# A change to a kernel

A Trainium2 kernel in raw Bass. Each change is traced through the code before it is run; then its result is given, and at the end why.

## The inputs

From the reference program:

~~~python
kernel_name = 'mk_lm_tower_d1_tok_ids1024_r4_4e2a29'
~~~

The reference program's inputs, by name, type and shape:

~~~text
x: int32 [4, 512]
L0_tok_weight: float32 [256, 50257]
L0_tok_bias: float32 [256]
L0_attn_x_r: float32 [1, 1, 256]
L0_attn_x_w: float32 [1, 1, 256]
L0_attn_x_k: float32 [1, 1, 256]
L0_attn_x_v: float32 [1, 1, 256]
L0_attn_x_a: float32 [1, 1, 256]
L0_attn_x_g: float32 [1, 1, 256]
L0_attn_w0: float32 [1, 1, 256]
L0_attn_w1: float32 [256, 64]
L0_attn_w2: float32 [64, 256]
L0_attn_a0: float32 [1, 1, 256]
L0_attn_a1: float32 [256, 64]
L0_attn_a2: float32 [64, 256]
L0_attn_v0: float32 [1, 1, 256]
L0_attn_v1: float32 [256, 32]
L0_attn_v2: float32 [32, 256]
L0_attn_g1: float32 [256, 128]
L0_attn_g2: float32 [128, 256]
L0_attn_k_k: float32 [1, 1, 256]
L0_attn_k_a: float32 [1, 1, 256]
L0_attn_r_k: float32 [4, 64]
L0_attn_Wr: float32 [256, 256]
L0_attn_Wk: float32 [256, 256]
L0_attn_Wv: float32 [256, 256]
L0_attn_Wo: float32 [256, 256]
L0_attn_ln_w: float32 [256]
L0_attn_ln_b: float32 [256]
L0_ffn_w_red: float32 [256, 16]
L0_ffn_wg: float32 [8, 16]
L0_ffn_W1: float32 [8, 256, 512]
L0_ffn_b1: float32 [8, 512]
L0_ffn_W2: float32 [8, 512, 256]
L0_ffn_b2: float32 [8, 256]
~~~

## The kernel

This version passes the check below. Parts that the changes do not touch are left out, as marked.

~~~python
from contextlib import ExitStack
import concourse.bass as bass
from concourse import mybir
F32 = mybir.dt.float32
U32 = mybir.dt.uint32
ALU = mybir.AluOpType
ACT = mybir.ActivationFunctionType
AX = mybir.AxisListType
B, T, C = 4, 512, 256
H, HS = 4, 64
L = 32
TILES = T // L
CH = 4
SLABS = TILES // CH
BLK = CH * B
NT = BLK * L
UN = 2 * CH * 2
E, HID, G = 8, 512, 16
HC = HID // 128
DECAY = -0.6065306597126334
LN_EPS, GN_EPS = 1e-5, 0.00064
VECS = ["x_r", "x_w", "x_k", "x_v", "x_a", "x_g", "w0", "a0", "v0", "k_k", "k_a", "r_k", "ln_w", "ln_b"]
CONSTS = [("ident", 128), ("ones_bd", 128), ("mean_bd", 128), ("strict_bd", 128), ("upto", L), ("pairs", L),
          ("eye", L), ("low", 4 * L), ("half", 2), ("iota", E)]
def build(nc, table, tokens, tok_bias, cvec, consts, W, w1, w2, a1, a2, v1, v2, g1, g2, w_red, wg, W1, b1, W2, b2, out):
    ctx = ExitStack()
    with ctx:
        def sem(name):
            return ctx.enter_context(nc.semaphore(name))
        at = [0]
        WORDS = 52000
        arena = ctx.enter_context(nc.sbuf_tensor("arena", [128, WORDS], F32))
        def carve(*dims):
            n = 1
            for d in dims:
                n *= d
            flat = arena[:, at[0]:at[0] + n]
            at[0] += n
            assert at[0] <= WORDS, at[0]
            if len(dims) == 1:
                return flat
            names = "abcdef"[:len(dims)]
            return flat.rearrange(f"p ({' '.join(names)}) -> p {' '.join(names)}",
                                  **{k: d for k, d in zip(names[:-1], dims[:-1])})
        res = carve(TILES, C)
        cst = {}
# ... lines 47 to 54 left out
        eps_ln = carve(1)
        eps_gn = carve(1)
        ids = carve(TILES).bitcast(U32)
        ident = cst["ident"]
        shared = at[0]
        bias_rows = carve(C)
        w_sb = {k: carve(2, C) for k in "rkvo"}
        w1_sb, a1_sb, v1_sb, g1_sb = carve(2, 64), carve(2, 64), carve(2, 32), carve(2, 128)
        w2_sb, a2_sb, v2_sb, g2_sb = carve(C), carve(C), carve(C), carve(C)
        xT = carve(2, CH + 1, B * L)
        def over(start, *dims):
            keep = at[0]
            at[0] = start
            buf = carve(*dims)
            at[0] = keep
            return buf
# ... lines 71 to 109 left out
        xn2 = carve(TILES, C)
        xT2 = carve(2, TILES * 128)
        red = carve(TILES * 128)
        logits, ex, onehot, picked = carve(TILES, E), carve(TILES, E), carve(TILES, E), carve(TILES, E)
        top, topf = carve(TILES, E), carve(TILES, E)
        topi = carve(TILES, E).bitcast(U32)
        esum, score = carve(TILES), carve(TILES)
        pickedT = carve(TILES * 128)
        wred_sb = carve(2, G)
        wg_sb, wgn, wgsq, wgT = carve(G), carve(G), carve(G), carve(E)
        wgs = carve(2)
        b1_sb = carve(E, HC)
        b2_sb = carve(C)
        W1_sb = [carve(2, HID) for _ in range(2)]
        W2_sb = [carve(HC, C) for _ in range(2)]
        hT = [carve(HC, NT) for _ in range(2)]
        ps = ctx.enter_context(nc.psum_tensor("ps", [128, 8, 512], F32))
        names = """consts_in weights_in ids_in rows_in ffn_in wexp_in0 wexp_in1 biased stats1_ok mom1_ok sd1_ok zeroed rstd1_ok
        xn_ok xT_ps xT_carry xT_ok xx_ok mix_ok  k_ps r_ps v_ps lv_ps lw_ps vg_ps la_ps w_ps lg_ps a_ps g_ps
        k_ok r_ok v_ok lv_ok lw_ok vg_ok la_ok w_ok lg_ok a_ok g_ok
        kk_ok sq_ok nrm_ps nrm_ok nmax_ok ninv_ok kkn_ok scan_ok prod_ok invp_ok t1_ok k2_ok rkr_ok rt_ps rtv_ok
        vd_ok vs_ok v2_ok vbd_ok ar_ok abd_ok bn_ok bbd_ok kbd_ok m_ps tok_ps tok_ok vcmp_ok
        masks_ok u0_ok x_ps x_ok t_ps t_ok u_ok ubd_ok
        w_ps_c w_ok_c sa_ps sa_ok sabd_ok s_ps y_ps s_sum s_ok sbd_ok yT_ok mean_ps yd_ok ysq_ok var_ps ysd_ok
        yinv_ok yz1 yz2 yz3 z_ok o_ps slab_ok
        stats2_ok mom2_ok sd2_ok rstd2_ok xn2_ok xT2_ps xT2_ok red_ps red_ok wgsq_ok wgsum_ok wgsd_ok wgmax_ok wginv_ok wgn_ok
        wgT_ps wgT_ok lg2_ps lg2_ok topv_ok topi_ok topf_ok onehot_ok dif_ok exp_ok esum_ok score_ok picked_ok
        pT_ps pT_ok b2_ps b2_ok h_ps h_ok o2_ps o2_ok  out_done""".split()
        s = {n: sem(n) for n in names}
        block = ctx.enter_context(nc.Block())
        def unit(p, c, b):
            return (p * CH + c) * 2 + b // 2
        @block.sync
        def _(sp):
            at_c = 0
            for name, width in CONSTS:
                sp.dma_start(cst[name], consts[:, at_c:at_c + width]).then_inc(s["consts_in"], 16)
                at_c += width
            sp.dma_start(cv, cvec[:, :]).then_inc(s["consts_in"], 16)
            sp.dma_start(bias_rows, tok_bias[:, :]).then_inc(s["consts_in"], 16)
            for n, key in enumerate("rkvo"):
                sp.dma_start(w_sb[key], W[n]).then_inc(s["weights_in"], 16)
            for dst, src in ((w1_sb, w1), (a1_sb, a1), (v1_sb, v1), (g1_sb, g1)):
                sp.dma_start(dst, src[:, :, :]).then_inc(s["weights_in"], 16)
            for dst, src, rows in ((w2_sb, w2, 64), (a2_sb, a2, 64), (v2_sb, v2, 32), (g2_sb, g2, 128)):
                sp.dma_start(dst[0:rows, :], src[:, :]).then_inc(s["weights_in"], 16)
            sp.wait_ge(s["slab_ok"], SLABS + 1)
            sp.dma_start(wred_sb, w_red[:, :, :]).then_inc(s["ffn_in"], 16)
            sp.dma_start(wg_sb[0:E, :], wg[:, :]).then_inc(s["ffn_in"], 16)
            sp.dma_start(b1_sb, b1[:, :, :]).then_inc(s["ffn_in"], 16)
            sp.dma_start(b2_sb[0:E, :], b2[:, :]).then_inc(s["ffn_in"], 16)
            for e in range(E):
                if e >= 2:
                    sp.wait_ge(s["o2_ps"], (e - 1) * TILES)
                sp.dma_start(W1_sb[e % 2], W1[e]).then_inc(s[f"wexp_in{e % 2}"], 16)
                sp.dma_start(W2_sb[e % 2], W2[e]).then_inc(s[f"wexp_in{e % 2}"], 16)
            for t in range(TILES):
                sp.wait_ge(s["o2_ok"], (E - 1) * TILES + t + 1)
                sp.dma_start(out[t], res[:, t, :]).then_inc(s["out_done"], 16)
            sp.wait_ge(s["out_done"], 16 * TILES)
        @block.gpsimd
        def _(pool):
            pool.dma_start(ids, tokens[:, :]).then_inc(s["ids_in"], 16)
            pool.wait_ge(s["ids_in"], 16)
            for t in range(TILES):
                pool.indirect_dma_start(out=res[:, t, :], out_offset=None, in_=table[:, :],
                                        in_offset=bass.IndirectOffsetOnAxis(ap=ids[:, t:t + 1], axis=0)
                                        ).then_inc(s["rows_in"], 16)
            with pool.Fori(0, SLABS) as i:
                n = i + 1
                pool.wait_ge(s["v_ok"], n)
                pool.wait_ge(s["slab_ok"], n)
                nc.gpsimd.tensor_tensor(v2nd, v, v, ALU.subtract).then_inc(s["vd_ok"], 1)
                pool.wait_ge(s["vd_ok"], n)
                pool.wait_ge(s["vg_ok"], n)
                nc.gpsimd.tensor_tensor(v2nd, v2nd, vgate, ALU.mult).then_inc(s["vs_ok"], 1)
                pool.wait_ge(s["vs_ok"], n)
                nc.gpsimd.tensor_tensor(v2nd, v2nd, v, ALU.add).then_inc(s["v2_ok"], 1)
        @block.scalar
        def _(act):
            act.wait_ge(s["mom1_ok"], 1)
            nc.scalar.activation(stdev, moments[:, :, 1], ACT.Sqrt, bias=eps_ln).then_inc(s["sd1_ok"], 1)
            act.wait_ge(s["zeroed"], 1)
            act.wait_ge(s["consts_in"], 16 * (len(CONSTS) + 2))
            with act.Fori(0, SLABS) as i:
                n = i + 1
                act.wait_ge(s["xT_ps"], n)
                nc.scalar.copy(xT[:, :, 0, :], xT[:, :, CH, :]).then_inc(s["xT_carry"], 1)
                act.wait_ge(s["xT_carry"], n)
                nc.scalar.copy(xT[:, :, 1:CH + 1, :], ps[:, 0:2, :].rearrange("p a (c t) -> p a c t", c=CH)).then_inc(s["xT_ok"], 1)
# ... lines 200 to 209 left out
                def sigmoid2(dst, bank, bias, ready, done):
                    act.wait_ge(s[ready], n)
                    nc.scalar.activation(dst[:, 0, :], ps[:, bank, :], ACT.Sigmoid, bias=vec[bias][:, 0:1])
                    nc.scalar.activation(dst[:, 1, :], ps[:, bank + 1, :], ACT.Sigmoid, bias=vec[bias][:, 1:2]).then_inc(s[done], 1)
# ... lines 214 to 272 left out
            act.wait_ge(s["wgsum_ok"], 1)
            nc.scalar.activation(wgs[0:E, 1:2], wgs[0:E, 0:1], ACT.Sqrt).then_inc(s["wgsd_ok"], 1)
            for t in range(0, TILES, CH):
                act.wait_ge(s["xT2_ps"], t // CH + 1)
                nc.scalar.copy(xT2[:, :, t * 128:(t + CH) * 128], ps[:, 0:2, :]).then_inc(s["xT2_ok"], 1)
            for t in range(SLABS):
                act.wait_ge(s["red_ps"], t + 1)
                nc.scalar.copy(red[0:G, t * NT:(t + 1) * NT], ps[0:G, 2 + t % 2, :]).then_inc(s["red_ok"], 1)
            act.wait_ge(s["dif_ok"], 1)
            nc.scalar.activation(ex, ex, ACT.Exp).then_inc(s["exp_ok"], 1)
            for e in range(E):
                for sl in range(SLABS):
                    g = e * SLABS + sl
                    if g >= 2:
                        act.wait_ge(s["o2_ps"], CH * (g - 1))
                    for m in range(HC):
                        act.wait_ge(s["h_ps"], g * HC + m + 1)
                        nc.scalar.activation(hT[g % 2][:, m, :], ps[:, m % 4, :], ACT.Gelu,
                                             bias=b1_sb[:, e, m:m + 1]).then_inc(s["h_ok"], 1)
        @block.vector
        def _(dve):
            V = nc.vector
            V.memset(eps_ln, LN_EPS)
            V.memset(eps_gn, GN_EPS).then_inc(s["slab_ok"], 1)
            V.memset(scan_keep, 1.0)
            V.memset(state, 0.0)
# ... lines 299 to 301 left out
            for buf in (a_bd, b_bd, k_bd, v_bd, u_bd):
                last = V.memset(buf, 0.0)
            last.then_inc(s["zeroed"], 1)
            dve.wait_ge(s["zeroed"], 1)
            V.memset(scan_keep.rearrange("p (b t) -> p b t", t=L)[:, :, 0:1], 0.0).then_inc(s["zeroed"], 1)
# ... lines 307 to 310 left out
                V.tensor_tensor(res[:, t, :], res[:, t, :], bias_rows, ALU.add).then_inc(s["biased"], 1)
# ... lines 312 to 321 left out
            with dve.Fori(0, SLABS) as i:
# ... lines 323 to 395 left out
                def per_unit(mask):
                    return mask.unsqueeze(1).broadcast_to([128, UN, L])
# ... lines 398 to 405 left out
                V.tensor_tensor(u_c, u_c, per_unit(cst["eye"]), ALU.add).then_inc(s["u_ok"], 1)
# ... lines 407 to 444 left out
                dve.wait_ge(s["yz2"], n)
                V.tensor_tensor(yd, yd, rtv, ALU.add).then_inc(s["yz3"], 1)
                dve.wait_ge(s["yz3"], n)
                V.tensor_tensor(tmp, yd, gate, ALU.mult).then_inc(s["z_ok"], 1)
                dve.wait_ge(s["o_ps"], n)
                rows = res[:, bass.ds(i * CH, CH), :].rearrange("p t c -> p (t c)")
                V.tensor_tensor(rows, ps[:, 4:6, :].rearrange("p a x -> p (a x)"), rows, ALU.add).then_inc(s["slab_ok"], 1)
            dve.wait_ge(s["slab_ok"], SLABS + 1)
            for t in range(TILES):
                V.bn_stats(stats[:, t, :], res[:, t, :]).then_inc(s["stats2_ok"], 1)
            for t in range(TILES):
                dve.wait_ge(s["stats2_ok"], t + 1)
                last = V.bn_aggr(moments[:, t, :], stats[:, t, :])
            last.then_inc(s["mom2_ok"], 1)
            dve.wait_ge(s["ffn_in"], 64)
            V.tensor_tensor(wgsq[0:E, :], wg_sb[0:E, :], wg_sb[0:E, :], ALU.mult).then_inc(s["wgsq_ok"], 1)
            dve.wait_ge(s["wgsq_ok"], 1)
            V.reduce_sum(wgs[0:E, 0:1], wgsq[0:E, :], axis=AX.X).then_inc(s["wgsum_ok"], 1)
            dve.wait_ge(s["sd2_ok"], 1)
            V.reciprocal(rstd, stdev).then_inc(s["rstd2_ok"], 1)
            dve.wait_ge(s["rstd2_ok"], 1)
            for t in range(TILES):
                V.tensor_scalar(xn2[:, t, :], res[:, t, :], moments[:, t, 0:1], rstd[:, t:t + 1],
                                ALU.subtract, ALU.mult).then_inc(s["xn2_ok"], 1)
            dve.wait_ge(s["wgsd_ok"], 1)
            V.tensor_scalar(wgs[0:E, 1:2], wgs[0:E, 1:2], 1e-4, None, ALU.max).then_inc(s["wgmax_ok"], 1)
            dve.wait_ge(s["wgmax_ok"], 1)
            V.reciprocal(wgs[0:E, 0:1], wgs[0:E, 1:2]).then_inc(s["wginv_ok"], 1)
            dve.wait_ge(s["wginv_ok"], 1)
            V.tensor_scalar(wgn[0:E, :], wg_sb[0:E, :], wgs[0:E, 0:1], None, ALU.mult).then_inc(s["wgn_ok"], 1)
            dve.wait_ge(s["wgT_ps"], 1)
            V.tensor_copy(wgT[0:G, :], ps[0:G, 4, 0:E]).then_inc(s["wgT_ok"], 1)
            dve.wait_ge(s["lg2_ps"], 1)
            V.tensor_copy(logits, ps[:, 5, 0:TILES * E].rearrange("p (t e) -> p t e", e=E)).then_inc(s["lg2_ok"], 1)
            dve.wait_ge(s["lg2_ok"], 1)
            for t in range(TILES):
                V.max(top[:, t, :], logits[:, t, :]).then_inc(s["topv_ok"], 1)
            for t in range(TILES):
                dve.wait_ge(s["topv_ok"], t + 1)
                last = V.max_index(topi[:, t, :], top[:, t, :], logits[:, t, :])
            last.then_inc(s["topi_ok"], 1)
            V.tensor_tensor(ex, logits, top[:, :, 0:1].broadcast_to([128, TILES, E]), ALU.subtract).then_inc(s["dif_ok"], 1)
            dve.wait_ge(s["topi_ok"], 1)
            V.tensor_copy(topf[:, :, 0:1], topi[:, :, 0:1]).then_inc(s["topf_ok"], 1)
            dve.wait_ge(s["topf_ok"], 1)
            V.tensor_tensor(onehot, cst["iota"].unsqueeze(1).broadcast_to([128, TILES, E]),
                            topf[:, :, 0:1].broadcast_to([128, TILES, E]), ALU.is_equal).then_inc(s["onehot_ok"], 1)
            dve.wait_ge(s["exp_ok"], 1)
            V.reduce_sum(esum, ex, axis=AX.X).then_inc(s["esum_ok"], 1)
            dve.wait_ge(s["esum_ok"], 1)
            V.reciprocal(score, esum).then_inc(s["score_ok"], 1)
            dve.wait_ge(s["score_ok"], 1)
            dve.wait_ge(s["onehot_ok"], 1)
            V.tensor_tensor(picked, onehot, score.unsqueeze(2).broadcast_to([128, TILES, E]), ALU.mult).then_inc(s["picked_ok"], 1)
            dve.wait_ge(s["picked_ok"], 1)
            for t in range(0, TILES, CH):
                dve.wait_ge(s["pT_ps"], t // CH + 1)
                V.tensor_copy(pickedT[0:E, t * 128:(t + CH) * 128], ps[0:E, 6, :]).then_inc(s["pT_ok"], 1)
            for t in range(TILES):
                dve.wait_ge(s["b2_ps"], t + 1)
                V.tensor_tensor(res[:, t, :], ps[:, 4 + t % 2, 0:C], res[:, t, :], ALU.add).then_inc(s["b2_ok"], 1)
            for e in range(E):
                for t in range(TILES):
                    g = e * TILES + t
                    dve.wait_ge(s["o2_ps"], g + 1)
                    if e == 0:
                        dve.wait_ge(s["b2_ok"], t + 1)
                    else:
                        dve.wait_ge(s["o2_ok"], g - TILES + 1)
                    V.scalar_tensor_tensor(out=res[:, t, :], in0=ps[:, 4 + g % 4, 0:C], scalar=picked[:, t, e:e + 1],
                                           in1=res[:, t, :], op0=ALU.mult, op1=ALU.add).then_inc(s["o2_ok"], 1)
        @block.tensor
        def _(pe):
            mm = nc.tensor.matmul
            pe.wait_ge(s["consts_in"], 16 * (len(CONSTS) + 2))
            pe.wait_ge(s["weights_in"], 16 * 12)
            pe.wait_ge(s["zeroed"], 1)
            with pe.Fori(0, SLABS) as i:
                n = i + 1
# ... lines 524 to 528 left out
                def full(w, src, bank):
                    for m in range(2):
                        for kt in range(2):
                            last = mm(ps[:, bank + m, :], w[:, kt, m * 128:(m + 1) * 128], src[:, kt, :], start=kt == 0, stop=kt == 1)
                    return last
                def down(w, src, bank, rows):
                    for kt in range(2):
                        last = mm(ps[0:rows, bank, :], w[:, kt, :], src[:, kt, :], start=kt == 0, stop=kt == 1)
                    return last
                def up(w, src, bank, rows):
                    for m in range(2):
                        last = mm(ps[:, bank + m, :], w[0:rows, m * 128:(m + 1) * 128], src[0:rows, :], start=True, stop=True)
                    return last
# ... lines 542 to 668 left out
                last.then_inc(s["o_ps"], 1)
            pe.wait_ge(s["slab_ok"], SLABS + 1)
            for t in range(0, TILES, CH):
                pe.wait_ge(s["xn2_ok"], t + CH)
                if t:
                    pe.wait_ge(s["xT2_ok"], t // CH)
                for p in range(2):
                    for c in range(CH):
                        last = nc.tensor.transpose(ps[:, p, c * 128:(c + 1) * 128], xn2[:, t + c, p * 128:(p + 1) * 128], ident)
                last.then_inc(s["xT2_ps"], 1)
            pe.wait_ge(s["ffn_in"], 64)
            for t in range(SLABS):
                pe.wait_ge(s["xT2_ok"], t + 1)
                if t >= 2:
                    pe.wait_ge(s["red_ok"], t - 1)
                for p in range(2):
                    last = mm(ps[0:G, 2 + t % 2, :], wred_sb[:, p, :], xT2[:, p, t * NT:(t + 1) * NT], start=p == 0, stop=p == 1)
                last.then_inc(s["red_ps"], 1)
            pe.wait_ge(s["wgn_ok"], 1)
            nc.tensor.transpose(ps[0:G, 4, 0:E], wgn[0:E, :], ident[0:E, 0:E]).then_inc(s["wgT_ps"], 1)
            pe.wait_ge(s["wgT_ok"], 1)
            pe.wait_ge(s["red_ok"], SLABS)
            for t in range(TILES):
                last = mm(ps[:, 5, t * E:(t + 1) * E], red[0:G, t * 128:(t + 1) * 128], wgT[0:G, :], start=True, stop=True)
            last.then_inc(s["lg2_ps"], 1)
            pe.wait_ge(s["picked_ok"], 1)
            for t in range(0, TILES, CH):
                if t:
                    pe.wait_ge(s["pT_ok"], t // CH)
                for c in range(CH):
                    last = nc.tensor.transpose(ps[0:E, 6, c * 128:(c + 1) * 128], picked[:, t + c, :], ident)
                last.then_inc(s["pT_ps"], 1)
            for t in range(TILES):
                pe.wait_ge(s["pT_ok"], t // CH + 1)
                if t >= 2:
                    pe.wait_ge(s["b2_ok"], t - 1)
                mm(ps[:, 4 + t % 2, 0:C], pickedT[0:E, t * 128:(t + 1) * 128], b2_sb[0:E, :], start=True, stop=True).then_inc(s["b2_ps"], 1)
            pe.wait_ge(s["b2_ok"], TILES)
            GROUPS = E * SLABS
            def hidden(g):
                e, sl = g // SLABS, g % SLABS
                if sl == 0:
                    pe.wait_ge(s[f"wexp_in{e % 2}"], 32 * (e // 2 + 1))
                for m in range(HC):
                    if g:
                        pe.wait_ge(s["h_ok"], (g - 1) * HC + m + 1)
                    for kt in range(2):
                        last = mm(ps[:, m, :], W1_sb[e % 2][:, kt, m * 128:(m + 1) * 128], xT2[:, kt, sl * NT:(sl + 1) * NT],
                                  start=kt == 0, stop=kt == 1)
                    last.then_inc(s["h_ps"], 1)
            def project(g):
                e, sl = g // SLABS, g % SLABS
                pe.wait_ge(s["h_ok"], (g + 1) * HC)
                for c in range(CH):
                    t = g * CH + c
                    if t >= 4:
                        pe.wait_ge(s["o2_ok"], t - 3)
                    for m in range(HC):
                        last = mm(ps[:, 4 + t % 4, 0:C], hT[g % 2][:, m, c * 128:(c + 1) * 128], W2_sb[e % 2][:, m, :],
                                  start=m == 0, stop=m == HC - 1)
                    last.then_inc(s["o2_ps"], 1)
            hidden(0)
            for g in range(1, GROUPS):
                hidden(g)
                project(g - 1)
            project(GROUPS - 1)
def kernel(**inputs):
    import numpy as np
    import concourse.bacc as bacc
    from concourse.bass_utils import run_bass_kernel_spmd
    a = {name: np.asarray(value) for name, value in inputs.items()}
    P = "L0_attn_"
    def two(w):
        return np.ascontiguousarray(w.reshape(2, 128, -1).transpose(1, 0, 2))
    row = np.arange(128)
    t = row % L
    col = np.arange(L)
    f = np.float32
    bd64 = (row[:, None] // 64 == row[None, :] // 64).astype(f)
    strict = (t[:, None] < col[None, :]).astype(f)
    low = [((t[:, None] // w == col[None, :] // w) & (t[:, None] % w >= w // 2) & (col[None, :] % w < w // 2)).astype(f)
           for w in (4, 8, 16, 32)]
    made = {
        "ident": np.eye(128, dtype=f), "ones_bd": bd64, "mean_bd": bd64 / f(HS),
        "strict_bd": ((row[:, None] // L == row[None, :] // L) & (t[:, None] < row[None, :] % L)).astype(f),
        "upto": (t[:, None] <= col[None, :]).astype(f),
        "pairs": strict * (t[:, None] // 2 == col[None, :] // 2).astype(f),
        "eye": (t[:, None] == col[None, :]).astype(f),
        "low": np.concatenate(low, axis=1),
        "half": (row[:, None] // L % 2 == np.arange(2)[None, :]).astype(f),
        "iota": np.broadcast_to(np.arange(E, dtype=f), (128, E)),
    }
    arrays = {
        "table": np.ascontiguousarray(a["L0_tok_weight"].T),
        "tokens": np.ascontiguousarray(a["x"].reshape(B, TILES, L).transpose(0, 2, 1).reshape(128, TILES)).view(np.uint32),
        "tok_bias": np.ascontiguousarray(np.broadcast_to(a["L0_tok_bias"], (128, C))),
        "cvec": np.ascontiguousarray(np.concatenate([a[P + v].reshape(2, 128).T for v in VECS], axis=1)),
        "consts": np.ascontiguousarray(np.concatenate([made[name] for name, _ in CONSTS], axis=1)),
        "W": np.stack([two(a[P + "W" + c]) for c in "rkvo"]),
        "w1": two(a[P + "w1"]), "w2": a[P + "w2"], "a1": two(a[P + "a1"]), "a2": a[P + "a2"],
        "v1": two(a[P + "v1"]), "v2": a[P + "v2"], "g1": two(a[P + "g1"]), "g2": a[P + "g2"],
        "w_red": two(a["L0_ffn_w_red"]), "wg": a["L0_ffn_wg"],
        "W1": np.ascontiguousarray(a["L0_ffn_W1"].reshape(E, 2, 128, HID).transpose(0, 2, 1, 3)),
        "b1": np.ascontiguousarray(a["L0_ffn_b1"].reshape(E, HC, 128).transpose(2, 0, 1)),
        "W2": np.ascontiguousarray(a["L0_ffn_W2"].reshape(E, HC, 128, C).transpose(0, 2, 1, 3)),
        "b2": a["L0_ffn_b2"],
    }
    arrays = {name: np.ascontiguousarray(value) for name, value in arrays.items()}
    nc = bacc.Bacc("TRN2", target_bir_lowering=False, num_devices=1)
    args = [nc.dram_tensor(name, value.shape, mybir.dt.from_np(value.dtype), kind="ExternalInput").ap()
            for name, value in arrays.items()]
    args.append(nc.dram_tensor("out", (TILES, 128, C), F32, kind="ExternalOutput").ap())
    build(nc, *args)
    got = run_bass_kernel_spmd(nc, [arrays], core_ids=[0]).results[0]["out"]
    return np.ascontiguousarray(np.asarray(got).reshape(TILES, B, L, C).transpose(1, 0, 2, 3).reshape(B, T, C))
~~~

## The check

Each version is built for the chip and then run in the instruction-level simulator with its race detector on. The run must end, and the outputs must be finite and agree with the reference within bounds. A version can fail by a data race, a semaphore race, a deadlock, NaN or inf, wrong values, a read of memory that it has not written, or a refusal by the build. The simulator fills memory that was never written with NaN and refuses most reads of bytes that still belong to an earlier tile.

## Change 1, to the kernel above

~~~diff
--- before.py
+++ after.py
@@ -17,12 +17,17 @@
 UN = 2 * CH * 2
 E, HID, G = 8, 512, 16
 HC = HID // 128
+ROUTE = """wgsq wgmax wginv lg2 topi topf count scan_t more start tiles end base passed start2 place place2 place3 owner owner2 esum""".split()
+SORTED = TILES + E
 DECAY = -0.6065306597126334
 LN_EPS, GN_EPS = 1e-5, 0.00064
 VECS = ["x_r", "x_w", "x_k", "x_v", "x_a", "x_g", "w0", "a0", "v0", "k_k", "k_a", "r_k", "ln_w", "ln_b"]
 CONSTS = [("ident", 128), ("ones_bd", 128), ("mean_bd", 128), ("strict_bd", 128), ("upto", L), ("pairs", L),
-          ("eye", L), ("low", 4 * L), ("half", 2), ("iota", E)]
-def build(nc, table, tokens, tok_bias, cvec, consts, W, w1, w2, a1, a2, v1, v2, g1, g2, w_red, wg, W1, b1, W2, b2, out):
+          ("eye", L), ("low", 4 * L), ("half", 2), ("iota", E),
+          ("before", 128), ("tile_rows", TILES), ("tile_no", SORTED)]
+def after(step):
+    return ROUTE.index(step) + 1
+def build(nc, table, tokens, tok_bias, cvec, consts, W, w1, w2, a1, a2, v1, v2, g1, g2, w_red, wg, W1, b1, W2, b2, sorted_x, sorted_o, out):
     ctx = ExitStack()
     with ctx:
         def sem(name):
@@ -55,6 +60,7 @@
         eps_ln = carve(1)
         eps_gn = carve(1)
         ids = carve(TILES).bitcast(U32)
+        zero_row = carve(C)
         ident = cst["ident"]
         shared = at[0]
         bias_rows = carve(C)
@@ -118,13 +124,27 @@
         wred_sb = carve(2, G)
         wg_sb, wgn, wgsq, wgT = carve(G), carve(G), carve(G), carve(E)
         wgs = carve(2)
-        b1_sb = carve(E, HC)
         b2_sb = carve(C)
-        W1_sb = [carve(2, HID) for _ in range(2)]
-        W2_sb = [carve(HC, C) for _ in range(2)]
-        hT = [carve(HC, NT) for _ in range(2)]
+        W1_sb = carve(E * 2 * HID)
+        W2_sb = carve(E * HC * C)
+        b1_sb = carve(E * HID)
+        ones_sb = carve(128)
+        keep_e = carve(E * TILES)
+        count, upto_t, start_t = carve(E, TILES), carve(E, TILES), carve(E, TILES)
+        more, tiles_e, end_e, base_e = carve(E, TILES), carve(E), carve(E), carve(E)
+        place_e, place_f = carve(TILES, E), carve(TILES)
+        place = carve(TILES).bitcast(U32)
+        passed, owner_f = carve(SORTED, E), carve(SORTED)
+        owner = carve(SORTED).bitcast(U32)
+        x_s = [carve(C) for _ in range(2)]
+        x_sT = [carve(2, 128) for _ in range(2)]
+        h_pre = [carve(HID) for _ in range(2)]
+        h_act = [carve(HID) for _ in range(2)]
+        hT = [carve(HC, 128) for _ in range(2)]
+        o_s = [carve(C) for _ in range(2)]
+        back = carve(TILES, C)
         ps = ctx.enter_context(nc.psum_tensor("ps", [128, 8, 512], F32))
-        names = """consts_in weights_in ids_in rows_in ffn_in wexp_in0 wexp_in1 biased stats1_ok mom1_ok sd1_ok zeroed rstd1_ok
+        names = """route consts_in weights_in ids_in rows_in ffn_in wexp_in0 wexp_in1 biased stats1_ok mom1_ok sd1_ok zeroed rstd1_ok
         xn_ok xT_ps xT_carry xT_ok xx_ok mix_ok  k_ps r_ps v_ps lv_ps lw_ps vg_ps la_ps w_ps lg_ps a_ps g_ps
         k_ok r_ok v_ok lv_ok lw_ok vg_ok la_ok w_ok lg_ok a_ok g_ok
         kk_ok sq_ok nrm_ps nrm_ok nmax_ok ninv_ok kkn_ok scan_ok prod_ok invp_ok t1_ok k2_ok rkr_ok rt_ps rtv_ok
@@ -132,9 +152,11 @@
         masks_ok u0_ok x_ps x_ok t_ps t_ok u_ok ubd_ok
         w_ps_c w_ok_c sa_ps sa_ok sabd_ok s_ps y_ps s_sum s_ok sbd_ok yT_ok mean_ps yd_ok ysq_ok var_ps ysd_ok
         yinv_ok yz1 yz2 yz3 z_ok o_ps slab_ok
-        stats2_ok mom2_ok sd2_ok rstd2_ok xn2_ok xT2_ps xT2_ok red_ps red_ok wgsq_ok wgsum_ok wgsd_ok wgmax_ok wginv_ok wgn_ok
-        wgT_ps wgT_ok lg2_ps lg2_ok topv_ok topi_ok topf_ok onehot_ok dif_ok exp_ok esum_ok score_ok picked_ok
-        pT_ps pT_ok b2_ps b2_ok h_ps h_ok o2_ps o2_ok  out_done""".split()
+        stats2_ok mom2_ok sd2_ok rstd2_ok xn2_ok xT2_ps xT2_ok red_ps red_ok  wgsum_ok wgsd_ok   wgn_ok
+        wgT_ps wgT_ok lg2_ps  topv_ok   onehot_ok dif_ok exp_ok  score_ok picked_ok
+        pT_ps pT_ok b2_ps b2_ok zero_ok cleared ffn_set wexp_in tot_ps
+                place_u    owner_u
+        scattered xs_in0 xs_in1 xsT_ps xsT_ok h_ps pre_ok act_ok hT_ps hT_ok o2_ps o2_ok o_out0 o_out1 back_in0 back_in1 back_in2 back_in3 final_ok out_done""".split()
         s = {n: sem(n) for n in names}
         block = ctx.enter_context(nc.Block())
         def unit(p, c, b):
@@ -151,20 +173,37 @@
                 sp.dma_start(w_sb[key], W[n]).then_inc(s["weights_in"], 16)
             for dst, src in ((w1_sb, w1), (a1_sb, a1), (v1_sb, v1), (g1_sb, g1)):
                 sp.dma_start(dst, src[:, :, :]).then_inc(s["weights_in"], 16)
+            sp.wait_ge(s["zero_ok"], 1)
+            sp.dma_start(sorted_x.rearrange("(q p) c -> p q c", p=128),
+                         zero_row.unsqueeze(1).broadcast_to([128, SORTED, C])).then_inc(s["cleared"], 16)
             for dst, src, rows in ((w2_sb, w2, 64), (a2_sb, a2, 64), (v2_sb, v2, 32), (g2_sb, g2, 128)):
                 sp.dma_start(dst[0:rows, :], src[:, :]).then_inc(s["weights_in"], 16)
             sp.wait_ge(s["slab_ok"], SLABS + 1)
             sp.dma_start(wred_sb, w_red[:, :, :]).then_inc(s["ffn_in"], 16)
             sp.dma_start(wg_sb[0:E, :], wg[:, :]).then_inc(s["ffn_in"], 16)
-            sp.dma_start(b1_sb, b1[:, :, :]).then_inc(s["ffn_in"], 16)
             sp.dma_start(b2_sb[0:E, :], b2[:, :]).then_inc(s["ffn_in"], 16)
             for e in range(E):
-                if e >= 2:
-                    sp.wait_ge(s["o2_ps"], (e - 1) * TILES)
-                sp.dma_start(W1_sb[e % 2], W1[e]).then_inc(s[f"wexp_in{e % 2}"], 16)
-                sp.dma_start(W2_sb[e % 2], W2[e]).then_inc(s[f"wexp_in{e % 2}"], 16)
-            for t in range(TILES):
-                sp.wait_ge(s["o2_ok"], (E - 1) * TILES + t + 1)
+                sp.dma_start(W1_sb[:, e * 2 * HID:(e + 1) * 2 * HID], W1[e]).then_inc(s["wexp_in"], 16)
+                sp.dma_start(W2_sb[:, e * HC * C:(e + 1) * HC * C], W2[e]).then_inc(s["wexp_in"], 16)
+            sp.dma_start(b1_sb, b1[:, :]).then_inc(s["wexp_in"], 16)
+            sp.wait_ge(s["scattered"], 16 * TILES)
+            for q in range(2):
+                sp.dma_start(x_s[q], sorted_x[q * 128:(q + 1) * 128, :]).then_inc(s[f"xs_in{q}"], 16)
+            with sp.Fori(0, SORTED // 2 - 1) as j:
+                for b in range(2):
+                    q = 2 * j + b
+                    sp.wait_ge(s["xsT_ps"], q + 1)
+                    sp.dma_start(x_s[b], sorted_x[bass.ds((q + 2) * 128, 128), :]).then_inc(s[f"xs_in{b}"], 16)
+                for b in range(2):
+                    q = 2 * j + b
+                    sp.wait_ge(s["o2_ok"], q + 1)
+                    sp.dma_start(sorted_o[bass.ds(q * 128, 128), :], o_s[b]).then_inc(s[f"o_out{b}"], 16)
+            for b in range(2):
+                q = SORTED - 2 + b
+                sp.wait_ge(s["o2_ok"], q + 1)
+                sp.dma_start(sorted_o[q * 128:(q + 1) * 128, :], o_s[b]).then_inc(s[f"o_out{b}"], 16)
+            for t in range(TILES):
+                sp.wait_ge(s["final_ok"], t + 1)
                 sp.dma_start(out[t], res[:, t, :]).then_inc(s["out_done"], 16)
             sp.wait_ge(s["out_done"], 16 * TILES)
         @block.gpsimd
@@ -185,6 +224,18 @@
                 nc.gpsimd.tensor_tensor(v2nd, v2nd, vgate, ALU.mult).then_inc(s["vs_ok"], 1)
                 pool.wait_ge(s["vs_ok"], n)
                 nc.gpsimd.tensor_tensor(v2nd, v2nd, v, ALU.add).then_inc(s["v2_ok"], 1)
+            pool.wait_ge(s["cleared"], 16)
+            pool.wait_ge(s["place_u"], 1)
+            pool.wait_ge(s["xn2_ok"], TILES)
+            for t in range(TILES):
+                pool.indirect_dma_start(out=sorted_x[:, :], out_offset=bass.IndirectOffsetOnAxis(ap=place[:, t:t + 1], axis=0),
+                                        in_=xn2[:, t, :], in_offset=None).then_inc(s["scattered"], 16)
+            for b in range(2):
+                pool.wait_ge(s[f"o_out{b}"], 16 * (SORTED // 2))
+            for t in range(TILES):
+                pool.indirect_dma_start(out=back[:, t, :], out_offset=None, in_=sorted_o[:, :],
+                                        in_offset=bass.IndirectOffsetOnAxis(ap=place[:, t:t + 1], axis=0)
+                                        ).then_inc(s[f"back_in{t // CH}"], 16)
         @block.scalar
         def _(act):
             act.wait_ge(s["mom1_ok"], 1)
@@ -280,18 +331,33 @@
                 nc.scalar.copy(red[0:G, t * NT:(t + 1) * NT], ps[0:G, 2 + t % 2, :]).then_inc(s["red_ok"], 1)
             act.wait_ge(s["dif_ok"], 1)
             nc.scalar.activation(ex, ex, ACT.Exp).then_inc(s["exp_ok"], 1)
-            for e in range(E):
-                for sl in range(SLABS):
-                    g = e * SLABS + sl
-                    if g >= 2:
-                        act.wait_ge(s["o2_ps"], CH * (g - 1))
-                    for m in range(HC):
-                        act.wait_ge(s["h_ps"], g * HC + m + 1)
-                        nc.scalar.activation(hT[g % 2][:, m, :], ps[:, m % 4, :], ACT.Gelu,
-                                             bias=b1_sb[:, e, m:m + 1]).then_inc(s["h_ok"], 1)
+            def copy_x(q, b):
+                act.wait_ge(s["xsT_ps"], q + 1)
+                if not isinstance(q, int) or q >= 2:
+                    act.wait_ge(s["h_ps"], q - 1 if isinstance(q, int) else q + 0 - 1)
+                nc.scalar.copy(x_sT[b], ps[:, b, 0:256].rearrange("p (a t) -> p a t", a=2)).then_inc(s["xsT_ok"], 1)
+            def gelu_h(q, b):
+                act.wait_ge(s["pre_ok"], q + 1)
+                nc.scalar.activation(h_act[b], h_pre[b], ACT.Gelu).then_inc(s["act_ok"], 1)
+            def copy_h(q, b):
+                act.wait_ge(s["hT_ps"], q + 1)
+                nc.scalar.copy(hT[b], ps[:, 4 + b, :].rearrange("p (a t) -> p a t", a=HC)).then_inc(s["hT_ok"], 1)
+            copy_x(0, 0)
+            gelu_h(0, 0)
+            copy_x(1, 1)
+            copy_h(0, 0)
+            gelu_h(1, 1)
+            with act.Fori(0, SORTED // 2 - 1) as j:
+                for b in range(2):
+                    q = 2 * j + b + 1
+                    copy_x(q + 1, b)
+                    copy_h(q, 1 - b)
+                    gelu_h(q + 1, b)
+            copy_h(SORTED - 1, 1)
         @block.vector
         def _(dve):
             V = nc.vector
+            V.memset(zero_row, 0.0).then_inc(s["zero_ok"], 1)
             V.memset(eps_ln, LN_EPS)
             V.memset(eps_gn, GN_EPS).then_inc(s["slab_ok"], 1)
             V.memset(scan_keep, 1.0)
@@ -450,15 +516,19 @@
                 rows = res[:, bass.ds(i * CH, CH), :].rearrange("p t c -> p (t c)")
                 V.tensor_tensor(rows, ps[:, 4:6, :].rearrange("p a x -> p (a x)"), rows, ALU.add).then_inc(s["slab_ok"], 1)
             dve.wait_ge(s["slab_ok"], SLABS + 1)
+            V.memset(ones_sb, 1.0)
+            V.memset(keep_e, 1.0).then_inc(s["ffn_set"], 1)
+            dve.wait_ge(s["ffn_set"], 1)
+            V.memset(keep_e.rearrange("p (e t) -> p e t", t=TILES)[:, :, 0:1], 0.0).then_inc(s["ffn_set"], 1)
             for t in range(TILES):
                 V.bn_stats(stats[:, t, :], res[:, t, :]).then_inc(s["stats2_ok"], 1)
             for t in range(TILES):
                 dve.wait_ge(s["stats2_ok"], t + 1)
                 last = V.bn_aggr(moments[:, t, :], stats[:, t, :])
             last.then_inc(s["mom2_ok"], 1)
-            dve.wait_ge(s["ffn_in"], 64)
-            V.tensor_tensor(wgsq[0:E, :], wg_sb[0:E, :], wg_sb[0:E, :], ALU.mult).then_inc(s["wgsq_ok"], 1)
-            dve.wait_ge(s["wgsq_ok"], 1)
+            dve.wait_ge(s["ffn_in"], 48)
+            V.tensor_tensor(wgsq[0:E, :], wg_sb[0:E, :], wg_sb[0:E, :], ALU.mult).then_inc(s["route"], 1)
+            dve.wait_ge(s["route"], after("wgsq"))
             V.reduce_sum(wgs[0:E, 0:1], wgsq[0:E, :], axis=AX.X).then_inc(s["wgsum_ok"], 1)
             dve.wait_ge(s["sd2_ok"], 1)
             V.reciprocal(rstd, stdev).then_inc(s["rstd2_ok"], 1)
@@ -467,31 +537,67 @@
                 V.tensor_scalar(xn2[:, t, :], res[:, t, :], moments[:, t, 0:1], rstd[:, t:t + 1],
                                 ALU.subtract, ALU.mult).then_inc(s["xn2_ok"], 1)
             dve.wait_ge(s["wgsd_ok"], 1)
-            V.tensor_scalar(wgs[0:E, 1:2], wgs[0:E, 1:2], 1e-4, None, ALU.max).then_inc(s["wgmax_ok"], 1)
-            dve.wait_ge(s["wgmax_ok"], 1)
-            V.reciprocal(wgs[0:E, 0:1], wgs[0:E, 1:2]).then_inc(s["wginv_ok"], 1)
-            dve.wait_ge(s["wginv_ok"], 1)
+            V.tensor_scalar(wgs[0:E, 1:2], wgs[0:E, 1:2], 1e-4, None, ALU.max).then_inc(s["route"], 1)
+            dve.wait_ge(s["route"], after("wgmax"))
+            V.reciprocal(wgs[0:E, 0:1], wgs[0:E, 1:2]).then_inc(s["route"], 1)
+            dve.wait_ge(s["route"], after("wginv"))
             V.tensor_scalar(wgn[0:E, :], wg_sb[0:E, :], wgs[0:E, 0:1], None, ALU.mult).then_inc(s["wgn_ok"], 1)
             dve.wait_ge(s["wgT_ps"], 1)
             V.tensor_copy(wgT[0:G, :], ps[0:G, 4, 0:E]).then_inc(s["wgT_ok"], 1)
             dve.wait_ge(s["lg2_ps"], 1)
-            V.tensor_copy(logits, ps[:, 5, 0:TILES * E].rearrange("p (t e) -> p t e", e=E)).then_inc(s["lg2_ok"], 1)
-            dve.wait_ge(s["lg2_ok"], 1)
+            V.tensor_copy(logits, ps[:, 5, 0:TILES * E].rearrange("p (t e) -> p t e", e=E)).then_inc(s["route"], 1)
+            dve.wait_ge(s["route"], after("lg2"))
             for t in range(TILES):
                 V.max(top[:, t, :], logits[:, t, :]).then_inc(s["topv_ok"], 1)
             for t in range(TILES):
                 dve.wait_ge(s["topv_ok"], t + 1)
                 last = V.max_index(topi[:, t, :], top[:, t, :], logits[:, t, :])
-            last.then_inc(s["topi_ok"], 1)
+            last.then_inc(s["route"], 1)
             V.tensor_tensor(ex, logits, top[:, :, 0:1].broadcast_to([128, TILES, E]), ALU.subtract).then_inc(s["dif_ok"], 1)
-            dve.wait_ge(s["topi_ok"], 1)
-            V.tensor_copy(topf[:, :, 0:1], topi[:, :, 0:1]).then_inc(s["topf_ok"], 1)
-            dve.wait_ge(s["topf_ok"], 1)
+            dve.wait_ge(s["route"], after("topi"))
+            V.tensor_copy(topf[:, :, 0:1], topi[:, :, 0:1]).then_inc(s["route"], 1)
+            dve.wait_ge(s["route"], after("topf"))
             V.tensor_tensor(onehot, cst["iota"].unsqueeze(1).broadcast_to([128, TILES, E]),
                             topf[:, :, 0:1].broadcast_to([128, TILES, E]), ALU.is_equal).then_inc(s["onehot_ok"], 1)
+            dve.wait_ge(s["ffn_set"], 2)
+            dve.wait_ge(s["tot_ps"], 1)
+            V.tensor_copy(count, ps[:, 4, 128:256].rearrange("p (t e) -> p e t", e=E)).then_inc(s["route"], 1)
+            dve.wait_ge(s["route"], after("count"))
+            V.tensor_tensor_scan(upto_t.rearrange("p e t -> p (e t)"), keep_e, count.rearrange("p e t -> p (e t)"), 0.0,
+                                 ALU.mult, ALU.add).then_inc(s["route"], 1)
+            dve.wait_ge(s["route"], after("scan_t"))
+            V.tensor_tensor(more, cst["tile_rows"].unsqueeze(1).broadcast_to([128, E, TILES]),
+                            upto_t[:, :, TILES - 1:TILES].broadcast_to([128, E, TILES]), ALU.is_lt).then_inc(s["route"], 1)
+            V.tensor_tensor(start_t, upto_t, count, ALU.subtract).then_inc(s["route"], 1)
+            dve.wait_ge(s["route"], after("more"))
+            V.reduce_sum(tiles_e, more, axis=AX.X).then_inc(s["route"], 1)
+            dve.wait_ge(s["route"], after("tiles"))
+            V.tensor_tensor_scan(end_e, ones_sb[:, 0:E], tiles_e, 0.0, ALU.mult, ALU.add).then_inc(s["route"], 1)
+            dve.wait_ge(s["route"], after("end"))
+            V.tensor_tensor(base_e, end_e, tiles_e, ALU.subtract).then_inc(s["route"], 1)
+            V.tensor_tensor(passed, end_e.unsqueeze(1).broadcast_to([128, SORTED, E]),
+                            cst["tile_no"].unsqueeze(2).broadcast_to([128, SORTED, E]), ALU.is_le).then_inc(s["route"], 1)
+            dve.wait_ge(s["route"], after("base"))
+            V.scalar_tensor_tensor(out=start_t, in0=base_e.unsqueeze(2).broadcast_to([128, E, TILES]), scalar=128.0, in1=start_t,
+                                   op0=ALU.mult, op1=ALU.add).then_inc(s["route"], 1)
+            dve.wait_ge(s["route"], after("start2"))
+            V.tensor_tensor(place_e, ps[:, 4, 0:128].rearrange("p (t e) -> p t e", e=E), start_t.rearrange("p e t -> p t e"),
+                            ALU.add).then_inc(s["route"], 1)
+            dve.wait_ge(s["route"], after("place"))
+            V.tensor_tensor(place_e, place_e, onehot, ALU.mult).then_inc(s["route"], 1)
+            dve.wait_ge(s["route"], after("place2"))
+            V.reduce_sum(place_f, place_e, axis=AX.X).then_inc(s["route"], 1)
+            dve.wait_ge(s["route"], after("place3"))
+            V.tensor_copy(place, place_f).then_inc(s["place_u"], 1)
+            dve.wait_ge(s["route"], after("passed"))
+            V.reduce_sum(owner_f, passed, axis=AX.X).then_inc(s["route"], 1)
+            dve.wait_ge(s["route"], after("owner"))
+            V.tensor_scalar(owner_f, owner_f, float(E - 1), None, ALU.min).then_inc(s["route"], 1)
+            dve.wait_ge(s["route"], after("owner2"))
+            V.tensor_copy(owner, owner_f).then_inc(s["owner_u"], 1)
             dve.wait_ge(s["exp_ok"], 1)
-            V.reduce_sum(esum, ex, axis=AX.X).then_inc(s["esum_ok"], 1)
-            dve.wait_ge(s["esum_ok"], 1)
+            V.reduce_sum(esum, ex, axis=AX.X).then_inc(s["route"], 1)
+            dve.wait_ge(s["route"], after("esum"))
             V.reciprocal(score, esum).then_inc(s["score_ok"], 1)
             dve.wait_ge(s["score_ok"], 1)
             dve.wait_ge(s["onehot_ok"], 1)
@@ -503,16 +609,34 @@
             for t in range(TILES):
                 dve.wait_ge(s["b2_ps"], t + 1)
                 V.tensor_tensor(res[:, t, :], ps[:, 4 + t % 2, 0:C], res[:, t, :], ALU.add).then_inc(s["b2_ok"], 1)
-            for e in range(E):
-                for t in range(TILES):
-                    g = e * TILES + t
-                    dve.wait_ge(s["o2_ps"], g + 1)
-                    if e == 0:
-                        dve.wait_ge(s["b2_ok"], t + 1)
-                    else:
-                        dve.wait_ge(s["o2_ok"], g - TILES + 1)
-                    V.scalar_tensor_tensor(out=res[:, t, :], in0=ps[:, 4 + g % 4, 0:C], scalar=picked[:, t, e:e + 1],
-                                           in1=res[:, t, :], op0=ALU.mult, op1=ALU.add).then_inc(s["o2_ok"], 1)
+            def pre(q, b):
+                e = dve.value_load(owner[0:1, bass.ds(q, 1)], min_val=0, max_val=E - 1)
+                dve.wait_ge(s["h_ps"], q + 1)
+                V.tensor_tensor(h_pre[b], ps[:, 2 + b, :], b1_sb[:, bass.ds(e * HID, HID)], ALU.add).then_inc(s["pre_ok"], 1)
+            def result(q, b):
+                dve.wait_ge(s["o2_ps"], q + 1)
+                if not isinstance(q, int) or q >= 2:
+                    dve.wait_ge(s[f"o_out{b}"], 16 * (q // 2) if isinstance(q, int) else (q - b) * 8)
+                V.tensor_copy(o_s[b], ps[:, 6 + b, 0:C]).then_inc(s["o2_ok"], 1)
+            dve.wait_ge(s["wexp_in"], 16 * (2 * E + 1))
+            dve.wait_ge(s["owner_u"], 1)
+            pre(0, 0)
+            pre(1, 1)
+            result(0, 0)
+            pre(2, 0)
+            result(1, 1)
+            with dve.Fori(1, SORTED // 2 - 1) as j:
+                for b in range(2):
+                    q = 2 * j + b
+                    pre(q + 1, 1 - b)
+                    result(q, b)
+            pre(SORTED - 1, 1)
+            result(SORTED - 2, 0)
+            result(SORTED - 1, 1)
+            for t in range(TILES):
+                dve.wait_ge(s[f"back_in{t // CH}"], 16 * CH)
+                V.scalar_tensor_tensor(out=res[:, t, :], in0=back[:, t, :], scalar=score[:, t:t + 1], in1=res[:, t, :],
+                                       op0=ALU.mult, op1=ALU.add).then_inc(s["final_ok"], 1)
         @block.tensor
         def _(pe):
             mm = nc.tensor.matmul
@@ -676,7 +800,7 @@
                     for c in range(CH):
                         last = nc.tensor.transpose(ps[:, p, c * 128:(c + 1) * 128], xn2[:, t + c, p * 128:(p + 1) * 128], ident)
                 last.then_inc(s["xT2_ps"], 1)
-            pe.wait_ge(s["ffn_in"], 64)
+            pe.wait_ge(s["ffn_in"], 48)
             for t in range(SLABS):
                 pe.wait_ge(s["xT2_ok"], t + 1)
                 if t >= 2:
@@ -691,6 +815,11 @@
             for t in range(TILES):
                 last = mm(ps[:, 5, t * E:(t + 1) * E], red[0:G, t * 128:(t + 1) * 128], wgT[0:G, :], start=True, stop=True)
             last.then_inc(s["lg2_ps"], 1)
+            pe.wait_ge(s["onehot_ok"], 1)
+            pe.wait_ge(s["wgT_ok"], 1)
+            mm(ps[:, 4, 0:128], cst["before"], onehot.rearrange("p t e -> p (t e)"), start=True, stop=True)
+            mm(ps[:, 4, 128:256], ones_sb, onehot.rearrange("p t e -> p (t e)"), start=True, stop=True).then_inc(s["tot_ps"], 1)
+            pe.wait_ge(s["route"], after("place"))
             pe.wait_ge(s["picked_ok"], 1)
             for t in range(0, TILES, CH):
                 if t:
@@ -704,34 +833,53 @@
                     pe.wait_ge(s["b2_ok"], t - 1)
                 mm(ps[:, 4 + t % 2, 0:C], pickedT[0:E, t * 128:(t + 1) * 128], b2_sb[0:E, :], start=True, stop=True).then_inc(s["b2_ps"], 1)
             pe.wait_ge(s["b2_ok"], TILES)
-            GROUPS = E * SLABS
-            def hidden(g):
-                e, sl = g // SLABS, g % SLABS
-                if sl == 0:
-                    pe.wait_ge(s[f"wexp_in{e % 2}"], 32 * (e // 2 + 1))
+            pe.wait_ge(s["wexp_in"], 16 * (2 * E + 1))
+            def up_x(q, b):
+                pe.wait_ge(s[f"xs_in{b}"], 16 * (q // 2 + 1) if isinstance(q, int) else (q - b) * 8 + 16)
+                if not isinstance(q, int) or q >= 2:
+                    pe.wait_ge(s["xsT_ok"], q - 1)
+                for p in range(2):
+                    last = nc.tensor.transpose(ps[:, b, p * 128:(p + 1) * 128], x_s[b][:, p * 128:(p + 1) * 128], ident)
+                last.then_inc(s["xsT_ps"], 1)
+            def up_h(q, b):
+                e = pe.value_load(owner[0:1, bass.ds(q, 1)], min_val=0, max_val=E - 1)
+                pe.wait_ge(s["xsT_ok"], q + 1)
+                if not isinstance(q, int) or q >= 2:
+                    pe.wait_ge(s["pre_ok"], q - 1)
+                for p in range(2):
+                    last = mm(ps[:, 2 + b, :], x_sT[b][:, p, :], W1_sb[:, bass.ds(e * (2 * HID) + p * HID, HID)], start=p == 0, stop=p == 1)
+                last.then_inc(s["h_ps"], 1)
+            def turn_h(q, b):
+                pe.wait_ge(s["act_ok"], q + 1)
+                if not isinstance(q, int) or q >= 2:
+                    pe.wait_ge(s["hT_ok"], q - 1)
                 for m in range(HC):
-                    if g:
-                        pe.wait_ge(s["h_ok"], (g - 1) * HC + m + 1)
-                    for kt in range(2):
-                        last = mm(ps[:, m, :], W1_sb[e % 2][:, kt, m * 128:(m + 1) * 128], xT2[:, kt, sl * NT:(sl + 1) * NT],
-                                  start=kt == 0, stop=kt == 1)
-                    last.then_inc(s["h_ps"], 1)
-            def project(g):
-                e, sl = g // SLABS, g % SLABS
-                pe.wait_ge(s["h_ok"], (g + 1) * HC)
-                for c in range(CH):
-                    t = g * CH + c
-                    if t >= 4:
-                        pe.wait_ge(s["o2_ok"], t - 3)
-                    for m in range(HC):
-                        last = mm(ps[:, 4 + t % 4, 0:C], hT[g % 2][:, m, c * 128:(c + 1) * 128], W2_sb[e % 2][:, m, :],
-                                  start=m == 0, stop=m == HC - 1)
-                    last.then_inc(s["o2_ps"], 1)
-            hidden(0)
-            for g in range(1, GROUPS):
-                hidden(g)
-                project(g - 1)
-            project(GROUPS - 1)
+                    last = nc.tensor.transpose(ps[:, 4 + b, m * 128:(m + 1) * 128], h_act[b][:, m * 128:(m + 1) * 128], ident)
+                last.then_inc(s["hT_ps"], 1)
+            def down_h(q, b):
+                e = pe.value_load(owner[0:1, bass.ds(q, 1)], min_val=0, max_val=E - 1)
+                pe.wait_ge(s["hT_ok"], q + 1)
+                if not isinstance(q, int) or q >= 2:
+                    pe.wait_ge(s["o2_ok"], q - 1)
+                for m in range(HC):
+                    last = mm(ps[:, 6 + b, 0:C], hT[b][:, m, :], W2_sb[:, bass.ds(e * (HC * C) + m * C, C)], start=m == 0, stop=m == HC - 1)
+                last.then_inc(s["o2_ps"], 1)
+            pe.wait_ge(s["owner_u"], 1)
+            up_x(0, 0)
+            up_h(0, 0)
+            up_x(1, 1)
+            up_h(1, 1)
+            turn_h(0, 0)
+            down_h(0, 0)
+            with pe.Fori(0, SORTED // 2 - 1) as j:
+                for b in range(2):
+                    q = 2 * j + b + 1
+                    up_x(q + 1, b)
+                    up_h(q + 1, b)
+                    turn_h(q, 1 - b)
+                    down_h(q, 1 - b)
+            turn_h(SORTED - 1, 1)
+            down_h(SORTED - 1, 1)
 def kernel(**inputs):
     import numpy as np
     import concourse.bacc as bacc
@@ -756,6 +904,9 @@
         "eye": (t[:, None] == col[None, :]).astype(f),
         "low": np.concatenate(low, axis=1),
         "half": (row[:, None] // L % 2 == np.arange(2)[None, :]).astype(f),
+        "before": (row[:, None] < row[None, :]).astype(f),
+        "tile_rows": np.broadcast_to(128 * np.arange(TILES, dtype=f), (128, TILES)),
+        "tile_no": np.broadcast_to(np.arange(SORTED, dtype=f), (128, SORTED)),
         "iota": np.broadcast_to(np.arange(E, dtype=f), (128, E)),
     }
     arrays = {
@@ -769,7 +920,7 @@
         "v1": two(a[P + "v1"]), "v2": a[P + "v2"], "g1": two(a[P + "g1"]), "g2": a[P + "g2"],
         "w_red": two(a["L0_ffn_w_red"]), "wg": a["L0_ffn_wg"],
         "W1": np.ascontiguousarray(a["L0_ffn_W1"].reshape(E, 2, 128, HID).transpose(0, 2, 1, 3)),
-        "b1": np.ascontiguousarray(a["L0_ffn_b1"].reshape(E, HC, 128).transpose(2, 0, 1)),
+        "b1": np.ascontiguousarray(np.broadcast_to(a["L0_ffn_b1"].reshape(1, E * HID), (128, E * HID))),
         "W2": np.ascontiguousarray(a["L0_ffn_W2"].reshape(E, HC, 128, C).transpose(0, 2, 1, 3)),
         "b2": a["L0_ffn_b2"],
     }
@@ -777,6 +928,7 @@
     nc = bacc.Bacc("TRN2", target_bir_lowering=False, num_devices=1)
     args = [nc.dram_tensor(name, value.shape, mybir.dt.from_np(value.dtype), kind="ExternalInput").ap()
             for name, value in arrays.items()]
+    args += [nc.dram_tensor(name, (SORTED * 128, C), F32, kind="Internal").ap() for name in ("sorted_x", "sorted_o")]
     args.append(nc.dram_tensor("out", (TILES, 128, C), F32, kind="ExternalOutput").ap())
     build(nc, *args)
     got = run_bass_kernel_spmd(nc, [arrays], core_ids=[0]).results[0]["out"]
~~~

### Trace

1. Diff, in order.
   - ROUTE names 21 steps, SORTED = 16 + 8 = 24, and three constants are added (128, 16 and 24 wide). Signature gains `sorted_x`, `sorted_o`.
   - `zero_row` is carved before `shared`. FFN buffers are recarved: full W1, W2, b1, routing arrays, double buffers, `back`.
   - Semaphores: `route` and others replace several.
   - SP: clears sorted_x, loads all weights, loops over 24 tiles, stores results.
   - Pool: 16 scatters, 16 gathers.
   - ACT, DVE, PE: routing arithmetic, then a pipeline on banks b, 2+b, 4+b, 6+b.
   - Host: new constants, b1 replicated, two DRAM scratch tensors.

2. Space. The FFN part in words: xn2, xT2, red 10240; logits through topi 896; esum, score 32; pickedT 2048; small weights and b2 346; W1, W2, b1 20480; routing arrays 1192; x_s, x_sT, h_pre, h_act, hT, o_s 4608; back 4096. Sum 43938. Below `shared`, the visible res 4096, constants 914, ids 16, zero_row 256 and eps 2, plus vectors and statistics, give about 5500. The line that returns `at[0]` to `shared` is left out. With such a reset the total is near 49400 of 52000, over 10 KB short of the limit; the SP wait on `slab_ok` before FFN loads fits that layout.

3. Overlaid bytes. W1_sb and others may now lie on attention buffers. DMAs follow `sp.wait_ge(s["slab_ok"], SLABS + 1)`, and the DVE memsets of ones_sb and keep_e follow the same wait. That count follows the last residual add, which waited `o_ps`. The remaining attention accesses are in left-out lines.

4. Input counts. ffn_in now has wred, wg, b2: 3 x 16 = 48, and both waits say 48. wexp_in has 2*8+1 = 17 DMAs, and both waits say 16*17, the full total. weights_in still has 12. `zero_ok` is raised by DVE's first instruction, so SP's wait in the middle of its loads cannot hang. consts_in waits use len(CONSTS). The DMA destination `W1_sb[:, e*1024:...]` is [128,1024] against a source [128,2,512]; the counts match in row order. Whether the builder insists on equal rank is not settled by printed lines; this stays a small risk.

5. route numbering. Issue order: wgsq, wgmax, wginv, lg2, topi, topf, count, scan_t, more, start, tiles, end, base, passed, start2, place, place2, place3, owner, owner2, esum. It equals the list. Only DVE increments it, and the Trainium skill's PSUM page describes that queue as strict FIFO. Each reader waits its producer: scan waits 7; more/start wait 8; tiles waits 9; end 11; base/passed 12; start2 waits 13, above start at 10; place 15; place2 16; place3 17; owner 18's later state covers passed at 14; owner2 19; the copy to `owner` waits 20.

6. Does DVE read onehot in place2 unfinished? It waited `tot_ps`, which PE raises after waiting `onehot_ok`. Closed. keep_e is closed by ffn_set 2, and ones_sb was issued before it and precedes `onehot_ok`.

7. Bank 4. PE's two matmuls write columns 0:128 and 128:256, both start=True. The second clears bits, not data, and neither accumulates further. wgT was read, `wgT_ok` waited. DVE reads count and place; PE's b2 matmul into bank 4 follows `pe.wait_ge(s["route"], after("place"))`. Bank 5 logits were read before onehot. Bank 6 has no other user then.

8. Values. before[k,m]=k<m gives earlier rows of the tile. ones gives totals on every partition. The scan multiplies by keep_e, zero at t=0, then adds: a running total per expert. more counts 128t < total, so total 129 gives 2 tiles and 2048 gives 16. At most 16+7 = 23 tiles are needed, below 24. owner = number of ends <= q, capped at 7. Place = before + start + 128*base: unique rows below 3072, exact in fp32.

9. Scatter. Pool waits `cleared` 16, place_u, and xn2_ok 16. The 16 scatters write disjoint rows, and SP reads only after scattered = 256, the full count. A detector that treated each scatter as touching the whole tensor would object, but the actual rows are distinct. Gathers wait 192 on each o_out; stores per parity are 11 + 1 = 12, 192.

10. In-flight DMA sharing. xs_in0: load 2 is issued after xsT_ps 1, and PE had waited load 0 fully. o_out: DVE writes o_s[b] for q only after 16*(q//2), so stores of one parity never overlap. back_in has one semaphore per four gathers, waited at 64.

11. First trips. PE: x0,h0,x1,h1,turn0,down0, then x2,h2,turn1,down1,x3,h3,turn2,down2. ACT: copy_x0, gelu0, copy_x1, copy_h0, gelu1, copy_x2, copy_h1, gelu2, copy_x3. DVE: pre0, pre1, result0, pre2, result1, pre3, result2. h1 needs copy_x1, which needs gelu0, pre0, h0: available. h3 needs copy_x3 after gelu2, pre2, h2: available. x4 needs SP past o2_ok 2, hence result1, after down1: available. No cycle.

12. Middle and last. up_x(q+1) with j=5, b=1 has q=13 inside: (13-1)*8+16=112=16*(13//2+1), correct. PE j=10,b=1 does x23,h23,turn22,down22, then turn23,down23. DVE ends its loop with pre22,result21, then pre23,result22,result23. ACT ends with copy_h23. SP's last load is tile 23. All 24 are covered.

13. Reuse of h_pre[b] by pre(q) while gelu(q-2) reads: no direct wait. pre waits h_ps q+1; PE issued up_h(q) after turn_h(q-2), which waited act_ok q-1. Covered, also for q=2 through turn0. h_act: gelu(q) follows pre(q), hence up_h(q), hence turn_h(q-2) complete, since matmuls complete in order. hT: copy_h(q) needs turn_h(q), after down_h(q-2). x_sT: explicit h_ps q-1.

14. PSUM reuse. up_x waits xsT_ok q-1, up_h pre_ok q-1, turn_h hT_ok q-1, down_h o2_ok q-1; each means tile q-2 was read. Entering the pipeline, xT2_ok, red_ok, pT_ok and b2_ok had all been waited.

15. Register reads. DVE and PE wait `owner_u` before value_load, and owner lies in 0..7. W1 slice end is 7*1024+512+512 = 8192, W2's is 7*1024+768+256 = 8192, and b1's is 4096: in bounds. Matmul layouts agree: x_sT gives tokens on output rows, W1 chunk p matches C half p, and b1 is replicated.

16. Final add reads res written by the b2 add without `b2_ok` on DVE. PE waited b2_ok 16 before up_x, and DVE waited h_ps after it: ordered. score is waited. b2 still enters through picked, and back is scaled by score once. Empty padding rows are zero-filled, so they stay finite.

17. Weighing. No certain failure follows. The riskiest new access is h_pre[b] rewritten without an act_ok wait, closed by `pe.wait_ge(s["act_ok"], q + 1)` before the next up_h. Residual doubts are the rank-mismatched weight DMAs, the unseen arena reset, and detector treatment of concurrent scatters. The version is expected to pass.

Verdict before the run: it passes the check (chance of passing: 77 in 100).

### Result

The version passed the check.

## Why change 1 passed

A near version failed with a semaphore race:

~~~text
SemaphoreRace: DVE (I-1341) waits for semaphore $247 back_in >= 16, which can be met by Pool (I-313) (incremented it to 16) and also by Pool (I-355) (incremented it to 240): on hardware the wait may pass after either.
~~~

From that version to this one:

~~~diff
--- before.py
+++ after.py
@@ -157,5 +157,5 @@
         pT_ps pT_ok b2_ps b2_ok zero_ok cleared ffn_set wexp_in tot_ps
                 place_u    owner_u
-        scattered xs_in0 xs_in1 xsT_ps xsT_ok h_ps pre_ok act_ok hT_ps hT_ok o2_ps o2_ok o_out0 o_out1 back_in final_ok out_done""".split()
+        scattered xs_in0 xs_in1 xsT_ps xsT_ok h_ps pre_ok act_ok hT_ps hT_ok o2_ps o2_ok o_out0 o_out1 back_in0 back_in1 back_in2 back_in3 final_ok out_done""".split()
         s = {n: sem(n) for n in names}
         block = ctx.enter_context(nc.Block())
@@ -236,5 +236,5 @@
                 pool.indirect_dma_start(out=back[:, t, :], out_offset=None, in_=sorted_o[:, :],
                                         in_offset=bass.IndirectOffsetOnAxis(ap=place[:, t:t + 1], axis=0)
-                                        ).then_inc(s["back_in"], 16)
+                                        ).then_inc(s[f"back_in{t // CH}"], 16)
         @block.scalar
         def _(act):
@@ -635,5 +635,5 @@
             result(SORTED - 1, 1)
             for t in range(TILES):
-                dve.wait_ge(s["back_in"], 16 * (t + 1))
+                dve.wait_ge(s[f"back_in{t // CH}"], 16 * CH)
                 V.scalar_tensor_tensor(out=res[:, t, :], in0=back[:, t, :], scalar=score[:, t:t + 1], in1=res[:, t, :],
                                        op0=ALU.mult, op1=ALU.add).then_inc(s["final_ok"], 1)
@@ -843,8 +843,8 @@
                 last.then_inc(s["xsT_ps"], 1)
             def up_h(q, b):
+                e = pe.value_load(owner[0:1, bass.ds(q, 1)], min_val=0, max_val=E - 1)
                 pe.wait_ge(s["xsT_ok"], q + 1)
                 if not isinstance(q, int) or q >= 2:
                     pe.wait_ge(s["pre_ok"], q - 1)
-                e = pe.value_load(owner[0:1, bass.ds(q, 1)], min_val=0, max_val=E - 1)
                 for p in range(2):
                     last = mm(ps[:, 2 + b, :], x_sT[b][:, p, :], W1_sb[:, bass.ds(e * (2 * HID) + p * HID, HID)], start=p == 0, stop=p == 1)
@@ -858,8 +858,8 @@
                 last.then_inc(s["hT_ps"], 1)
             def down_h(q, b):
+                e = pe.value_load(owner[0:1, bass.ds(q, 1)], min_val=0, max_val=E - 1)
                 pe.wait_ge(s["hT_ok"], q + 1)
                 if not isinstance(q, int) or q >= 2:
                     pe.wait_ge(s["o2_ok"], q - 1)
-                e = pe.value_load(owner[0:1, bass.ds(q, 1)], min_val=0, max_val=E - 1)
                 for m in range(HC):
                     last = mm(ps[:, 6 + b, 0:C], hT[b][:, m, :], W2_sb[:, bass.ds(e * (HC * C) + m * C, C)], start=m == 0, stop=m == HC - 1)
~~~

The place most easily broken is the return path. Sixteen indirect gathers into `back` are issued from Pool with no wait between them, so several are in flight together.

The Trainium skill's DMA page says a DMA's increment of 16 comes from engines that finish independently, and that with two DMAs in flight on one semaphore, a later one's completions can fill an earlier one's count. A value proves that data landed only if each increment it does not count is ordered after the wait or after the increments it counts.

The near version raised one `back_in` for all 16 and waited `16 * (t + 1)`. Its message names that first wait, `>= 16`, as reachable by I-313 (to 16) and by I-355 (to 240, the fifteenth step). So the wait for `back[:, 0, :]` could pass on another gather's increment.

The passing version raises `back_in{t // CH}` and waits `16 * CH` = 64. Four gathers share each semaphore, 4 x 16 = 64, so the wait needs all four. The rule's ground, that a later DMA's completions can fill an earlier one's count, comes from the skill page and the message.

The scatters keep the same rule with `sp.wait_ge(s["scattered"], 16 * TILES)` = 256. The moved `value_load` lines also differ, but the message does not concern them.

On a chip. No chip run of this version is shown, and a pass in the simulator leaves that open.

The trace in hindsight. The forecast was right. Step 10 decides it: "one semaphore per four gathers, waited at 64" is the line that the near version lacked, though the step does not say why 64, the group's full total, matters. The space sum (43938 words), the route numbers, the 192 on each `o_out`, the 112 of the middle trip and the slice ends recount correctly. Step 17 names `h_pre` as the riskiest access; the near run points to the gathers. The pass settles three doubts for the check: the weight DMAs of unequal rank build, the arena fits, and the 16 scatters raise no race. Step 2's reset to `shared` and step 3's remaining attention accesses rested on left-out lines.

To carry over. Where a change adds several DMAs in flight on one semaphore, check that each wait asks for the sum of all the increments on it, except those ordered after the wait or after the increments that it counts; a wait for a partial count of unordered increments does not show which DMA landed.
